# A change to a kernel

A Trainium2 kernel in Tile for eight cores. Each change is traced through the code before it is run; then its result is given, and at the end why.

## The inputs

From the reference program:

~~~python
kernel_name = 'mk_seq_postln_d1_jaxref_r8_846206'
~~~

The reference program's inputs, by name, type and shape, before any split over the cores:

~~~text
L0_attn_X: bfloat16 [2, 1024, 256]
L0_attn_ln_g: bfloat16 [256]
L0_attn_ln_b: bfloat16 [256]
L0_attn_Wq: bfloat16 [256, 256]
L0_attn_bq: bfloat16 [256]
L0_attn_Wk: bfloat16 [256, 256]
L0_attn_bk: bfloat16 [256]
L0_attn_Wv: bfloat16 [256, 256]
L0_attn_bv: bfloat16 [256]
L0_attn_Wo: bfloat16 [256, 256]
L0_attn_bo: bfloat16 [256]
L0_ffn_U: bfloat16 [8, 256, 64]
L0_ffn_V: bfloat16 [8, 64, 256]
L0_ffn_W1: bfloat16 [256, 256]
L0_ffn_b1: bfloat16 [256]
L0_ffn_W2: bfloat16 [256, 8]
L0_ffn_b2: bfloat16 [8]
~~~

## The kernel

This version passes the check below.

~~~python
import concourse.bass as bass
import concourse.tile as tile
from concourse import mybir
F32 = mybir.dt.float32
BF16 = mybir.dt.bfloat16
I32 = mybir.dt.int32
ALU = mybir.AluOpType
ACTF = mybir.ActivationFunctionType
AX = mybir.AxisListType
SHIFT = 33.0
FB_ENGINES = (mybir.EngineType.PE, mybir.EngineType.DVE, mybir.EngineType.Activation, mybir.EngineType.Pool, mybir.EngineType.SP)
NEG = -1.0e30
SUM_MIN, SUM_MAX = 1.0e-32, 1.0e36
ALL_OK = 0x45000000
def input_shard_spec():
    return {"L0_attn_X": ("core_a", None, None)}
def kernel(tc, ins, outs):
    nc = tc.nc
    X = ins["L0_attn_X"]
    out = outs[0]
    with tc.sbuf_pool(name="cst", bufs=1) as cst, tc.sbuf_pool(name="wk", bufs=2) as wk, \
            tc.sbuf_pool(name="pp", bufs=6) as pp, \
            tc.psum_pool(name="ps_s", bufs=2) as ps_s, tc.psum_pool(name="ps_m", bufs=2) as ps_m, \
            tc.psum_pool(name="ps_a", bufs=2) as ps_a, \
            tc.manual_schedule(engines={mybir.EngineType.PE, mybir.EngineType.Pool, mybir.EngineType.DVE, mybir.EngineType.Activation}):
        def T(shape, dt, name):
            return cst.tile(shape, dt, name=name)
        x2 = X[0, :, :]
        xT = [T([128, 2, 512], BF16, "xT%d" % n) for n in range(2)]
        xr = [T([128, 4, 256], BF16, "xr%d" % n) for n in range(2)]
        xo = T([128, 2, 1, 256], BF16, "xo")
        wq = T([128, 2, 256], BF16, "wq")
        wkk = T([128, 2, 256], BF16, "wkk")
        wv = T([128, 2, 256], BF16, "wv")
        wo = T([128, 2, 256], BF16, "wo")
        w1 = T([128, 2, 256], BF16, "w1")
        w2 = T([128, 2, 8], BF16, "w2")
        u_sb = T([128, 2, 8, 64], BF16, "u_sb")
        vT = T([128, 2, 512], BF16, "vT")
        g = T([128, 2], BF16, "g")
        b = T([128, 2], BF16, "b")
        bq = T([128, 2], BF16, "bq")
        bv = T([128, 2], BF16, "bv")
        b1 = T([128, 2], BF16, "b1")
        bo = T([1, 256], BF16, "bo")
        b2 = T([1, 8], BF16, "b2")
        def wap(n):
            return ins[n].rearrange("(t p) e -> p t e", p=128)
        def vap(n):
            return ins[n].rearrange("(t p) -> p t", p=128)
        def xr_load(n):
            nc.scalar.dma_start(out=xr[n][:], in_=x2[512 * n:512 * (n + 1), :].rearrange("(t p) d -> p t d", p=128))
        nc.gpsimd.dma_start(out=g[:], in_=vap("L0_attn_ln_g"))
        xr_load(0)
        nc.sync.dma_start(out=wkk[:], in_=wap("L0_attn_Wk"))
        nc.sync.dma_start_transpose(out=xT[0][:], in_=x2[0:512, :])
        nc.scalar.dma_start(out=wq[:], in_=wap("L0_attn_Wq"))
        nc.scalar.dma_start(out=wv[:], in_=wap("L0_attn_Wv"))
        nc.scalar.preload_act_table_set("natural_log_exp_and_others")
        onesb = T([128, 128], BF16, "onesb")
        ident = T([128, 128], BF16, "ident")
        cen = T([128, 2, 128], BF16, "cen")
        negt = T([128, 132], BF16, "negt")
        Lw = T([128, 132], BF16, "Lw")
        L = T([128, 128], BF16, "L")
        W01 = T([128, 132], BF16, "W01")
        M01 = T([128, 32], BF16, "M01")
        pidx = T([128, 1], I32, "pidx")
        m_eo = T([128, 2], F32, "m_eo")
        eps = T([128, 1], F32, "eps")
        vp = T([128, 8, 8, 48], BF16, "vp")
        gf = T([128, 2], F32, "gf")
        gd = T([128, 2], BF16, "gd")
        gq = T([128, 2, 256], BF16, "gq")
        gv = T([128, 2, 256], BF16, "gv")
        nc.vector.memset(onesb[:], 1.0)
        nc.vector.memset(cen[:, 1, :], -1.0 / 256)
        nc.vector.memset(eps[:], 1e-5)
        nc.gpsimd.iota(pidx[:], pattern=[[0, 1]], base=0, channel_multiplier=1)
        nc.gpsimd.affine_select(out=ident[:], in_=onesb[:], pattern=[[-1, 128]], compare_op=ALU.is_equal,
                                fill=0.0, base=0, channel_multiplier=1)
        nc.gpsimd.dma_start(out=b[:], in_=vap("L0_attn_ln_b"))
        nc.gpsimd.dma_start(out=bq[:], in_=vap("L0_attn_bq"))
        nc.gpsimd.tensor_scalar(out=cen[:, 0, :], in0=ident[:], scalar1=-1.0 / 256, scalar2=None, op0=ALU.add)
        nc.gpsimd.memset(negt[:], NEG)
        for r in range(4):
            nc.gpsimd.affine_select(out=Lw[32 * r:32 * r + 32, :], in_=negt[32 * r:32 * r + 32, :], pattern=[[1, 132]],
                                    compare_op=ALU.is_gt, fill=0.0, base=-3, channel_multiplier=-4)
        nc.gpsimd.memset(vp[:, 0:4, :, 16:32], 1.0)
        nc.gpsimd.dma_start(out=bv[:], in_=vap("L0_attn_bv"))
        nc.gpsimd.dma_start(out=b1[:], in_=vap("L0_ffn_b1"))
        nc.gpsimd.memset(vp[:, 4:8, :, 16:32], 1.0)
        nc.gpsimd.memset(W01[:], 1.0)
        nc.gpsimd.affine_select(out=W01[:], in_=W01[:], pattern=[[1, 132]], compare_op=ALU.is_ge, fill=0.0, base=0, channel_multiplier=-1)
        nc.gpsimd.dma_start(out=bo[:], in_=ins["L0_attn_bo"][:].unsqueeze(0))
        nc.gpsimd.dma_start(out=w2[:], in_=wap("L0_ffn_W2"))
        nc.gpsimd.dma_start(out=b2[:], in_=ins["L0_ffn_b2"][:].unsqueeze(0))
        Mw = T([128, 516], F32, "Mw")
        nc.gpsimd.memset(Mw[:], NEG)
        nc.gpsimd.affine_select(out=Mw[:], in_=Mw[:], pattern=[[1, 516]], compare_op=ALU.is_gt, fill=0.0, base=-3, channel_multiplier=-4)
        b1f = T([128, 2], F32, "b1f")
        nc.gpsimd.tensor_copy(out=b1f[:], in_=b1[:])
        xr_load(1)
        nc.sync.dma_start_transpose(out=xT[1][:], in_=x2[512:1024, :])
        nc.sync.dma_start(out=wo[:], in_=wap("L0_attn_Wo"))
        pid_sp = nc.sync.partition_id()
        c_sp = pid_sp % 4
        nc.sync.dma_start(
            out=xo[:],
            in_=x2.rearrange("(h p c) d -> p h c d", h=2, c=4)[:, :, bass.ds(c_sp, 1), :],
        )
        for t in range(2):
            nc.sync.dma_start(out=u_sb[:, t, :, :], in_=ins["L0_ffn_U"].rearrange("k (t p) r -> t p k r", p=128)[t])
        nc.sync.dma_start(out=w1[:], in_=wap("L0_ffn_W1"))
        nc.sync.dma_start_transpose(out=vT[:], in_=ins["L0_ffn_V"].rearrange("k r d -> (k r) d"))
        st = T([128, 8, 6], F32, "st")
        mv = T([128, 8, 2], F32, "mv")
        rk = T([128, 8], F32, "rk")
        rhi = T([128, 8], BF16, "rhi")
        rlo = T([128, 8], BF16, "rlo")
        lnv = T([128, 8], F32, "lnv")
        def stats_dve(ts):
            for t in ts:
                nc.vector.bn_stats(out=st[:, t, :], in_=xr[t // 4][:, t % 4, :])
        def aggr_dve(ts):
            for t in ts:
                nc.vector.bn_aggr(out=mv[:, t, :], in_=st[:, t, :])
        def stats_act(n):
            s = slice(4 * n, 4 * n + 4)
            nc.scalar.activation(out=lnv[:, s], in_=mv[:, s, 1], func=ACTF.Ln, bias=eps[:, 0:1])
            nc.scalar.activation(out=rk[:, s], in_=lnv[:, s], func=ACTF.Exp, scale=-0.5)
        def split(n):
            s = slice(4 * n, 4 * n + 4)
            nc.vector.tensor_copy(out=rhi[:, s], in_=rk[:, s])
            nc.vector.tensor_tensor(out=rlo[:, s], in0=rk[:, s], in1=rhi[:, s], op=ALU.subtract)
        def stile():
            return ps_s.tile([128, 2, 512], F32, name="s")
        def mtile(shape, dt=F32):
            return ps_m.tile(shape, dt, name="m")
        def atile():
            return ps_a.tile([128, 512], F32, name="acc")
        ck = T([128, 2, 256], BF16, "ck")
        cq = T([128, 2, 256], BF16, "cq")
        cv = T([128, 2, 256], BF16, "cv")
        kT = T([128, 2, 1024], BF16, "kT")
        qm = T([128, 2, 2, 256], BF16, "qm")
        cqv = T([128, 2], F32, "cqv")
        pbv = T([128, 2], F32, "pbv")
        cvb = T([128, 2], BF16, "cvb")
        def rB(n, p):
            for i in range(2):
                for t in range(4):
                    nc.tensor.matmul(p[:, 128 * t:128 * (t + 1)],
                                     lhsT=(rhi, rlo)[i][:, 4 * n + t:4 * n + t + 1].broadcast_to([128, 128]), rhs=ident[:],
                                     start=i == 0 and t == 0, stop=i == 1, skip_group_check=True)
        def kmm(n, T_, dst):
            for kt in range(2):
                nc.tensor.matmul(dst, lhsT=ck[:, kt, 128 * T_:128 * (T_ + 1)], rhs=xT[n][:, kt, :], start=kt == 0, stop=kt == 1)
        def qmm(h, T_, dst):
            for kt in range(2):
                nc.tensor.matmul(dst, lhsT=cq[:, kt, 128 * T_:128 * (T_ + 1)],
                                 rhs=xT[h][:, kt, :].rearrange("p (i c) -> p c i", c=4)[:, bass.ds(c_pe, 1), :],
                                 start=kt == 0, stop=kt == 1)
        def vmm(t, dst):
            for kt in range(2):
                nc.tensor.matmul(dst, lhsT=xT[t // 4][:, kt, 128 * (t % 4):128 * (t % 4 + 1)], rhs=cv[:, kt, :],
                                 start=kt == 0, stop=kt == 1)
        def vevac(t, src, eng):
            dst = vp[:, t, :, :].rearrange("p a (e x) -> p a e x", x=16)[:, :, 0:3:2, :]
            src = src.rearrange("p (a e d) -> p a e d", e=2, d=16)
            if eng is nc.scalar:
                nc.scalar.mul(out=dst, in_=src, mul=rk[:, t:t + 1])
            else:
                eng.tensor_scalar(out=dst, in0=src, scalar1=rk[:, t:t + 1], scalar2=None, op0=ALU.mult)
        def qevac(h, T_, q, rbs):
            qt = wk.tile([128, 1, 128], F32, name="qt")
            rown = rbs.rearrange("p (i c) -> p c i", c=4)[:, bass.ds(c_dve, 1), :]
            nc.vector.tensor_tensor(out=qt[:], in0=q, in1=rown, op=ALU.mult)
            for e in range(2):
                nc.vector.tensor_scalar(out=qm[:, T_, e, 128 * h:128 * (h + 1)], in0=qt[:, 0, :], scalar1=cqv[:, T_:T_ + 1],
                                        scalar2=m_eo[:, e:e + 1], op0=ALU.add, op1=ALU.mult)
        def dummy(dst, n, width=512):
            for _ in range(n):
                nc.tensor.matmul(dst[:, 0:width], lhsT=onesb[:], rhs=onesb[:, 0:1].broadcast_to([128, width]), start=True, stop=True)
        if True:
            sA, sB = stile(), stile()
            dummy(sA[:, 1, :], 10)
            pid_pe = nc.tensor.partition_id()
            c_pe = pid_pe % 4
            pid_dve = nc.vector.partition_id()
            c_dve = pid_dve % 4
            nc.vector.tensor_scalar(out=pidx[:], in0=pidx[:], scalar1=16, scalar2=None, op0=ALU.bitwise_and)
            nc.vector.tensor_scalar(out=m_eo[:, 0:1], in0=pidx[:], scalar1=0.0, scalar2=None, op0=ALU.is_equal)
            nc.vector.tensor_scalar(out=m_eo[:, 1:2], in0=pidx[:], scalar1=0.0, scalar2=None, op0=ALU.is_gt)
            nc.vector.tensor_copy(out=gf[:], in_=g[:])
            nc.vector.tensor_scalar(out=gd[:], in0=g[:], scalar1=1.0 / 256, scalar2=None, op0=ALU.mult)
            pc_k = atile()
            for kt in range(2):
                nc.tensor.matmul(pc_k[:, 0:256], lhsT=gd[:, kt:kt + 1].broadcast_to([128, 128]), rhs=wkk[:, kt, :],
                                 start=kt == 0, stop=kt == 1)
            dummy(sA[:, 1, :], 3)
            stats_dve(range(4))
            aggr_dve(range(4))
            def center(dst, src, ps):
                pc = ps.rearrange("p (m e) -> p m e", m=2)
                for mt in range(2):
                    for kt in range(2):
                        nc.tensor.matmul(pc[:, mt, :], lhsT=cen[:, 0 if mt == kt else 1, :], rhs=src[:, kt, :],
                                         start=kt == 0, stop=kt == 1)
                nc.scalar.copy(out=dst[:], in_=pc)
            for t in range(2):
                nc.scalar.mul(out=gq[:, t, :], in_=wq[:, t, :], mul=gf[:, t:t + 1])
            stats_act(0)
            for t in range(2):
                nc.vector.scalar_tensor_tensor(out=ck[:, t, :], in0=wkk[:, t, :], scalar=gf[:, t:t + 1], in1=pc_k[:, 0:256],
                                               op0=ALU.mult, op1=ALU.subtract)
            center(cq, gq, sA[:, 0, :])
            split(0)
            for t in range(2):
                nc.vector.tensor_scalar(out=gv[:, t, :], in0=wv[:, t, :], scalar1=gf[:, t:t + 1], scalar2=None, op0=ALU.mult)
            pb = mtile([128, 4])
            for i, w in enumerate((wq, wv)):
                for T_ in range(2):
                    for kt in range(2):
                        nc.tensor.matmul(pb[:, 2 * i + T_:2 * i + T_ + 1], lhsT=w[:, kt, 128 * T_:128 * (T_ + 1)], rhs=b[:, kt:kt + 1],
                                         start=kt == 0, stop=kt == 1)
            rb0, rbs0 = atile(), T([128, 512], F32, "rbs0")
            rB(0, rb0)
            nc.scalar.copy(out=rbs0[:], in_=rb0[:])
            kmm(0, 0, sB[:, 0, :])
            pq0 = atile()
            pq0v = pq0[:, 0:256].rearrange("p (t i) -> p t i", t=2)
            for T_ in range(2):
                qmm(0, T_, pq0v[:, T_:T_ + 1, :])
            pcv = mtile([128, 512])
            center(cv, gv, pcv[:])
            nc.vector.tensor_copy(out=L[:].unsqueeze(1), in_=Lw[:, bass.ds(3 - c_dve, 128)].unsqueeze(1))
            nc.vector.tensor_tensor(out=cqv[:], in0=pb[:, 0:2], in1=bq[:], op=ALU.add)
            nc.vector.tensor_copy(out=pbv[:], in_=pb[:, 2:4])
            stats_dve(range(4, 5))
            nc.vector.tensor_tensor(out=kT[:, 0, 0:512], in0=sB[:, 0, :], in1=rbs0[:], op=ALU.mult)
            qevac(0, 0, pq0v[:, 0:1, :], rbs0[:])
            kt1 = mtile([128, 512])
            kmm(0, 1, kt1[:])
            pv = {}
        def f_m01():
            nc.vector.tensor_copy(out=M01[:].unsqueeze(2),
                                  in_=W01[:, bass.ds(c_dve, 128)].rearrange("p (x c) -> p x c", c=4)[:, :, 0:1])
        def f_mask(k):
            def f():
                for o, w in ((0, 128), (224, 64)):
                    blk = P_t[k][:, :, o:o + 2 * w].rearrange("p r (s x) -> p r s x", s=2)[:, :, :, 0:32]
                    nc.gpsimd.tensor_tensor(out=blk, in0=blk, in1=M01[:].unsqueeze(1).unsqueeze(1).broadcast_to([128, 4, 2, 32]), op=ALU.mult)
            return f
        def f_kq1():
            nc.vector.tensor_tensor(out=kT[:, 1, 0:512], in0=kt1[:], in1=rbs0[:], op=ALU.mult)
            qevac(0, 1, pq0v[:, 1:2, :], rbs0[:])
        def f_vm(t):
            def f():
                if t % 2 == 0:
                    pv[t // 2] = mtile([128, 2, 256])
                vmm(t, pv[t // 2][:, t % 2, :])
            return f
        def f_ve(t):
            return lambda: vevac(t, pv[t // 2][:, t % 2, :], nc.vector)
        def f_st():
            stats_dve(range(5, 8))
            aggr_dve(range(4, 8))
        def f_act1():
            stats_act(1)
        def f_split():
            split(1)
        uT = T([128, 4, 256], BF16, "uT")
        rbs1 = T([128, 512], F32, "rbs1")
        pq1 = []
        def f_qmm1():
            pq1.append(mtile([128, 2, 128]))
            for T_ in range(2):
                qmm(1, T_, pq1[0][:, T_:T_ + 1, :])
        def f_rb1():
            nc.vector.tensor_tensor(out=cvb[:], in0=pbv[:], in1=bv[:], op=ALU.add)
            p = atile()
            rB(1, p)
            nc.vector.tensor_copy(out=rbs1[:], in_=p[:])
        def f_q1(T_):
            return lambda: qevac(1, T_, pq1[0][:, T_:T_ + 1, :], rbs1[:])
        xob = T([128, 2, 256], BF16, "xob")
        def f_cbo():
            p = mtile([128, 512])
            for T_ in range(2):
                nc.tensor.matmul(p[:, 0:256], lhsT=cvb[:, T_:T_ + 1].broadcast_to([128, 128]), rhs=wo[:, T_, :], start=T_ == 0, stop=False)
            nc.tensor.matmul(p[:, 0:256], lhsT=onesb[0:1, :], rhs=bo[:], start=False, stop=True)
            nc.vector.tensor_tensor(out=xob[:], in0=xo[:, :, 0, :], in1=p[:, 0:256].unsqueeze(1).broadcast_to([128, 2, 256]), op=ALU.add)
        def f_k1(T_):
            def f():
                pk = mtile([128, 512])
                kmm(1, T_, pk[:])
                nc.vector.tensor_tensor(out=kT[:, T_, 512:1024], in0=pk[:], in1=rbs1[:], op=ALU.mult)
            return f
        def f_v1(tt):
            def f():
                pv = mtile([128, 2, 256])
                for j in range(2):
                    vmm(2 * tt + j, pv[:, j, :])
                for j in range(2):
                    vevac(2 * tt + j, pv[:, j, :], nc.vector)
            return f
        def f_u(jj):
            def f():
                pu = mtile([128, 2, 256], BF16)
                for j in range(2):
                    for dt in range(2):
                        nc.tensor.transpose(pu[:, j, 128 * dt:128 * (dt + 1)],
                                            u_sb[:, dt, 4 * jj + 2 * j:4 * jj + 2 * j + 2, :].rearrange("p k r -> p (k r)"), ident[:])
                nc.vector.tensor_copy(out=uT[:, 2 * jj:2 * jj + 2, :], in_=pu[:])
            return f
        yo = [T([128, 256], BF16, "y0"), T([128, 256], BF16, "y1")]
        avs = [T([128, 2, 128], BF16, "av%d" % h) for h in range(2)]
        recs = [T([128, 2, 2, 4], F32, "rec%d" % h) for h in range(2)]
        pairs = []
        order = [(0, T_, e, 0) for T_ in range(2) for e in range(2)]
        order += [(1, T_, e, c) for c in range(2) for T_ in range(2) for e in range(2)]
        for h, T_, e, c in order:
            segs, off = [], 0
            for t in range(4 * c, 4 * c + 4):
                c0 = 32 * (t - 4 * h) if t // 4 == h else 0
                segs.append((t, c0, 128 - c0, off))
                off += 128 - c0
            pairs.append((h, T_, e, segs, off, e == 0 and c == 0, e == 1 and c == h))
        S_t, P_t, acc_t = {}, {}, {}
        PE_MASK = {11}
        def dum(n, width=256):
            def f():
                if (0, 0) not in acc_t:
                    acc_t[0, 0] = atile()
                for _ in range(n):
                    nc.tensor.matmul(acc_t[0, 0][:, 256:256 + width], lhsT=onesb[:], rhs=onesb[:, 0:1].broadcast_to([128, width]), start=True, stop=True)
            return f
        def emit_S(k, rp):
            h, T_, e, segs, width, first, last = pairs[k]
            if rp == 0:
                P_t[k] = pp.tile([128, 4, 512], BF16, name="P")
            S = stile()
            for (t, c0, w, off) in segs:
                diag = t // 4 == h and k in PE_MASK
                for rr in range(2):
                    r = 2 * rp + rr
                    nc.tensor.matmul(S[:, rr, off:off + w], lhsT=kT[32 * r:32 * r + 32, T_, 128 * t:128 * (t + 1)],
                                     rhs=qm[32 * r:32 * r + 32, T_, e, 128 * h + c0:128 * h + c0 + w],
                                     start=True, stop=not diag, skip_group_check=True)
                if diag:
                    for rr in range(2):
                        r = 2 * rp + rr
                        nc.tensor.matmul(S[:, rr, off:off + 32], lhsT=L[32 * r:32 * r + 32, :],
                                         rhs=ident[32 * r:32 * r + 32, 32 * r:32 * r + 32], start=False, stop=True,
                                         skip_group_check=True)
            nc.scalar.activation(out=P_t[k][:, 2 * rp:2 * rp + 2, 0:width], in_=S[:, :, 0:width], func=ACTF.Exp,
                                 scale=0.25, bias=-SHIFT)
        def emit_PV(k):
            h, T_, e, segs, width, first, last = pairs[k]
            if first and (h, T_) not in acc_t:
                acc_t[h, T_] = atile()
            acc = acc_t[h, T_]
            P = P_t[k]
            for (t, c0, w, off) in segs:
                for r in range(4):
                    nc.tensor.matmul(acc[32 * r:32 * r + 32, 128 * e + c0:128 * e + c0 + w],
                                     lhsT=vp[:, t, 4 * T_ + r, 16 * e:16 * e + 32], rhs=P[:, r, off:off + w],
                                     start=first and t == 0, stop=True, skip_group_check=True, tile_position=(0, 32 * r))
        def fin(h, T_):
            def f():
                acc = acc_t[h, T_]
                tt = wk.tile([128, 288], F32, name="tt")
                avn = wk.tile([128, 4, 2, 16], BF16, name="avn")
                rec = recs[h][:, T_, :, :]
                nc.vector.transpose(out=tt[:, 0:256], in_=acc[:, 0:256])
                nc.vector.reciprocal(out=rec, in_=tt[:, 16:240].rearrange("p (e x) -> p e x", e=2)[:, :, 0:97:32])
                nc.vector.tensor_tensor(out=avn[:].rearrange("p b e d -> p e b d"),
                                        in0=tt[:].rearrange("p (e x) -> p e x", e=2)[:, :, 0:128].rearrange("p e (b x) -> p e b x", x=32)[:, :, :, 0:16],
                                        in1=rec.unsqueeze(3).broadcast_to([128, 2, 4, 16]), op=ALU.mult)
                nc.vector.transpose(out=avs[h][:, T_, :], in_=avn[:].rearrange("p b e d -> p (b e d)"))
            return f
        def ln_tiles(nm):
            return wk.tile([128, 2], F32, name=nm + "m"), wk.tile([128, 1], F32, name=nm + "r")
        def ln_a(src, mr, nm, bias):
            s6 = wk.tile([128, 6], F32, name=nm + "s")
            l = wk.tile([128, 1], F32, name=nm + "l")
            nc.vector.bn_stats(out=s6[:], in_=src)
            nc.vector.bn_aggr(out=mr[0][:], in_=s6[:])
            nc.scalar.activation(out=l[:], in_=mr[0][:, 1:2], func=ACTF.Ln, bias=bias)
            nc.scalar.activation(out=mr[1][:], in_=l[:], func=ACTF.Exp, scale=-0.5)
        def ln_b(src, mr, dst):
            nc.vector.tensor_scalar(out=dst, in0=src, scalar1=mr[0][:, 0:1], scalar2=mr[1][:, 0:1],
                                    op0=ALU.subtract, op1=ALU.mult)
        shares = {}
        def tail(h, redo=False, share=None):
            def pm(big=False):
                if h == 1 and big and not redo:
                    return stile()[:, 0, :]
                return mtile([128, 512])[:]
            po = pm(True)[:, 0:256]
            x1 = wk.tile([128, 256], BF16, name="x1")
            x1T = wk.tile([128, 2, 128], BF16, name="x1T")
            hT = wk.tile([128, 2, 128], BF16, name="hT")
            nm = wk.tile([128, 1], F32, name="nm")
            ex = wk.tile([128, 8], BF16, name="ex")
            es = wk.tile([128, 1], F32, name="es")
            vxs = wk.tile([128, 512], F32, name="vxs")
            ee = wk.tile([128, 1], F32, name="ee")
            x1e = wk.tile([128, 256], BF16, name="x1e")
            vx = wk.tile([128, 4, 128], BF16, name="vx")
            mr1 = ln_tiles("l1")
            mr2 = share[1] if share else ln_tiles("l2")
            def s0():
                nc.tensor.matmul(po, lhsT=ident[:], rhs=xob[:, h, :], start=True, stop=False)
            def s1():
                for T_ in range(2):
                    nc.tensor.matmul(po, lhsT=avs[h][:, T_, :], rhs=wo[:, T_, :], start=False, stop=T_ == 1)
                ln_a(po, mr1, "l1", eps[:, 0:1])
            def s1b():
                ln_b(po, mr1, x1[:])
            def s2():
                pt = mtile([128, 2, 128], BF16)
                for dt in range(2):
                    nc.tensor.transpose(pt[:, dt, :], x1[:, 128 * dt:128 * (dt + 1)], ident[:])
                nc.vector.tensor_copy(out=x1T[:], in_=pt[:])
            def s3():
                ph = [pm(True)[:, 0:128], pm()[:, 0:128]]
                for mt in range(2):
                    for kt in range(2):
                        nc.tensor.matmul(ph[mt], lhsT=w1[:, kt, 128 * mt:128 * (mt + 1)], rhs=x1T[:, kt, :],
                                         start=kt == 0, stop=kt == 1)
                    if h == 1 and mt == 1:
                        nc.scalar.activation(out=hT[:, mt, :], in_=ph[mt], func=ACTF.Relu, bias=b1f[:, mt:mt + 1])
                    else:
                        nc.vector.tensor_scalar(out=hT[:, mt, :], in0=ph[mt], scalar1=b1f[:, mt:mt + 1], scalar2=0.0,
                                                op0=ALU.add, op1=ALU.max)
            def s4():
                pl = mtile([128, 8])
                nc.tensor.matmul(pl[:], lhsT=onesb[0:1, :], rhs=b2[:], start=True, stop=False)
                for mt in range(2):
                    nc.tensor.matmul(pl[:], lhsT=hT[:, mt, :], rhs=w2[:, mt, :], start=False, stop=mt == 1)
                pvx = pm(True)
                for j in range(4):
                    for kt in range(2):
                        nc.tensor.matmul(pvx[:, 128 * j:128 * (j + 1)], lhsT=vT[:, kt, 128 * j:128 * (j + 1)], rhs=x1T[:, kt, :],
                                         start=kt == 0, stop=kt == 1)
                nc.vector.tensor_reduce(out=nm[:], in_=pl[:], axis=AX.X, op=ALU.max, negate=True)
                nc.scalar.activation(out=ex[:], in_=pl[:], func=ACTF.Exp, bias=nm[:])
                if h == 0:
                    nc.vector.tensor_copy(out=vxs[:], in_=pvx)
                else:
                    nc.scalar.copy(out=vxs[:], in_=pvx)
                nc.vector.tensor_reduce(out=es[:], in_=ex[:], axis=AX.X, op=ALU.add)
                nc.vector.tensor_scalar(out=x1e[:], in0=x1[:], scalar1=es[:], scalar2=None, op0=ALU.mult)
                nc.vector.scalar_tensor_tensor(out=ee[:], in0=es[:], scalar=1e-5, in1=es[:], op0=ALU.mult, op1=ALU.mult)
            peb = []
            def s5():
                p = mtile([128, 512])
                peb.append(p)
                for k in range(8):
                    nc.tensor.matmul(p[64 * (k % 2):64 * (k % 2) + 64, 128 * (k // 2):128 * (k // 2 + 1)],
                                     lhsT=ex[:, k:k + 1].broadcast_to([128, 64]),
                                     rhs=ident[:], start=True, stop=True, skip_group_check=True)
                for jj in range(2):
                    nc.vector.tensor_tensor(out=vx[:, 2 * jj:2 * jj + 2, :].rearrange("p a b -> p (a b)"),
                                            in0=p[:, 256 * jj:256 * (jj + 1)], in1=vxs[:, 256 * jj:256 * (jj + 1)], op=ALU.mult)
            def s6():
                pf = share[0] if share else pm(True)[:, 0:256]
                if not redo or h == 0:
                    shares[h] = (pf, mr2)
                nc.tensor.matmul(pf, lhsT=ident[:], rhs=x1e[:], start=True, stop=False)
                for j in range(4):
                    nc.tensor.matmul(pf, lhsT=vx[:, j, :], rhs=uT[:, j, :], start=False, stop=j == 3)
                ln_a(pf, mr2, "l2", ee[:, 0:1])
            def s7():
                ln_b(shares[h][0], mr2, yo[h][:])
            return [s0, s1, s1b, s2, s3, s4, s5, s6, s7]
        ok = [T([128, 2, 2, 4], BF16, "ok%d" % h) for h in range(2)]
        okn = [T([1, 1], F32, "okn%d" % h) for h in range(2)]
        flag = {}
        def guard(h, T_):
            def f():
                a = wk.tile([128, 2, 4], F32, name="ga")
                c = wk.tile([128, 2, 4], F32, name="gc")
                rec = recs[h][:, T_, :, :]
                nc.gpsimd.tensor_scalar(out=a[:], in0=rec, scalar1=1.0 / SUM_MAX, scalar2=None, op0=ALU.is_ge)
                nc.gpsimd.tensor_scalar(out=c[:], in0=rec, scalar1=1.0 / SUM_MIN, scalar2=None, op0=ALU.is_le)
                nc.gpsimd.tensor_tensor(out=ok[h][:, T_, :, :], in0=a[:], in1=c[:], op=ALU.mult)
            return f
        def guard_sum(h):
            def f():
                p = mtile([1, 16])
                nc.tensor.matmul(p[:], lhsT=onesb[:, 0:1], rhs=ok[h][:].rearrange("p a b c -> p (a b c)"), start=True, stop=True)
                nc.vector.tensor_reduce(out=okn[h][:], in_=p[:], axis=AX.X, op=ALU.add)
            return f
        def load_flag(h):
            def f():
                flag[h] = nc.values_load(okn[h][:].bitcast(I32), engines=FB_ENGINES, min_val=0, max_val=ALL_OK,
                                         skip_runtime_bounds_check_because="the count of a 0/1 tile lies in its bounds")
            return f
        xnm, xsm, xP, xPT = T([128, 1], F32, "xnm"), T([128, 1], F32, "xsm"), T([128, 2, 512], BF16, "xP"), T([128, 4, 128], BF16, "xPT")
        xq, xV = T([128, 4, 128], BF16, "xq"), T([128, 8, 224], BF16, "xV")
        xS, mk = T([128, 2, 512], F32, "xS"), T([128, 512], F32, "mk")
        qflat = qm[:].rearrange("p t e i -> p (t e) i")
        vflat = vp[:].rearrange("p t a x -> p t (a x)")
        def exact(h):
            n = 512 * (h + 1)
            xSf, xPf = xS[:].rearrange("p a b -> p (a b)")[:, 0:n], xP[:].rearrange("p a b -> p (a b)")[:, 0:n]
            nc.vector.tensor_copy(out=mk[:].unsqueeze(1), in_=Mw[:, bass.ds(3 - c_dve, 512)].unsqueeze(1))
            nc.vector.memset(avs[h][:], 0.0)
            nc.vector.memset(xq[:], 0.0)
            with tc.For_i(0, 4, 1) as i:
                T_ = i // 2
                acc = atile()
                for r in range(4):
                    R = slice(32 * r, 32 * r + 32)
                    nc.vector.tensor_copy(out=xq[R, r:r + 1, :], in_=qflat[R, bass.ds(i, 1), 128 * h:128 * h + 128])
                nc.vector.tensor_copy(out=xV[:, 0:4 * h + 4, 0:176], in_=vflat[:, 0:4 * h + 4, bass.ds(192 * T_ + 16 * (i % 2), 176)])
                nc.vector.memset(xV[:, 0:4 * h + 4, bass.ds(16 - 16 * (i % 2), 192)].rearrange("p t (r x) -> p t r x", x=48)[:, :, :, 0:16], 0.0)
                for r in range(4):
                    R = slice(32 * r, 32 * r + 32)
                    for c in range(h + 1):
                        S = mtile([128, 512])
                        nc.tensor.matmul(S[:].unsqueeze(1), lhsT=xq[:, r, :], rhs=kT[:, bass.ds(T_, 1), 512 * c:512 * c + 512],
                                         start=True, stop=True)
                        if c == h:
                            nc.vector.tensor_tensor(out=xS[:, c, :], in0=S[:], in1=mk[:], op=ALU.add)
                        else:
                            nc.vector.tensor_copy(out=xS[:, c, :], in_=S[:])
                    nc.vector.tensor_reduce(out=xnm[:], in_=xSf, axis=AX.X, op=ALU.max, negate=True)
                    nc.vector.tensor_scalar(out=xnm[:], in0=xnm[:], scalar1=0.25, scalar2=None, op0=ALU.mult)
                    nc.scalar.activation(out=xPf, in_=xSf, func=ACTF.Exp, scale=0.25, bias=xnm[:])
                    nc.vector.tensor_reduce(out=xsm[:], in_=xPf, axis=AX.X, op=ALU.add)
                    nc.vector.reciprocal(out=xsm[:], in_=xsm[:])
                    nc.vector.tensor_scalar(out=xPf, in0=xPf, scalar1=xsm[:], scalar2=None, op0=ALU.mult)
                    for c in range(h + 1):
                        pt = mtile([128, 4, 128], BF16)
                        for j in range(4):
                            nc.tensor.transpose(pt[:, j, :], xP[:, c, 128 * j:128 * (j + 1)], ident[:])
                        nc.vector.tensor_copy(out=xPT[:], in_=pt[:])
                        for j in range(4):
                            nc.tensor.matmul(acc[R, 0:128], lhsT=xV[:, 4 * c + j, 48 * r:48 * r + 32],
                                             rhs=xPT[:, j, :], start=c == 0 and j == 0, stop=c == h and j == 3,
                                             skip_group_check=True, tile_position=(0, 32 * r))
                av = avs[h][:, bass.ds(T_, 1), :]
                nc.vector.tensor_tensor(out=av, in0=acc[:, 0:128].unsqueeze(1), in1=av, op=ALU.add)
        tails = {}
        def start_tail(h, n):
            def f():
                tails[h] = tail(h)
                for i in range(n):
                    tails[h][i]()
            return f
        def st_(h, i):
            return lambda: tails[h][i]()
        def f_dummy(n, width=512):
            def f():
                d = mtile([128, 512])
                dummy(d, n, width)
            return f
        def fallback(h, n):
            load_flag(h)()
            with tc.If(flag[h] < ALL_OK, preferred_fallthrough_block=False):
                exact(h)
                ts = tail(h, True, shares[1] if h else None)
                for i in range(n):
                    ts[i]()
        ev = [T([128, 8, 256], BF16, "ev0"), T([128, 8, 256], BF16, "ev1")]
        def gather(h):
            with tc.collective(replica_groups=[list(range(8))], shared_outs=[ev[h][:]], sems=1) as cc:
                inc = cc.remote_dma_broadcast_einops(ev[h][:], yo[h][:], remote_sem=cc.sems[0], repeat="R p f -> S p R f")
                cc.wait_inc(cc.sems[0], inc, acquire=[ev[h][:]])
            dst = out.rearrange("b (h p c) d -> h p b (c d)", h=2, p=128, c=4)[h]
            (nc.sync if h == 0 else nc.scalar).dma_start(out=dst, in_=ev[h][:].rearrange("p (b c) d -> p b (c d)", b=2))
        def S(k, rp):
            return lambda: emit_S(k, rp)
        def PV(k):
            return lambda: emit_PV(k)
        seq = [dum(4), S(0, 0), S(0, 1), f_m01, f_mask(0), f_st, f_kq1, f_vm(0), dum(1), S(1, 0), f_vm(1), S(1, 1), f_act1, f_mask(1), f_split, f_ve(0), f_ve(1), dum(3),
               S(2, 0), f_qmm1, S(2, 1), f_mask(2), dum(1), f_rb1, f_q1(0),
               S(3, 0), dum(2), S(3, 1), f_mask(3), f_vm(2), f_vm(3), f_ve(2), f_ve(3), dum(3),
               S(4, 0), dum(2), S(4, 1), f_q1(1), dum(2), PV(0), dum(1),
               S(5, 0), PV(1), fin(0, 0), guard(0, 0), S(5, 1), PV(2), PV(3), fin(0, 1), guard(0, 1),
               S(6, 0), f_k1(0), S(6, 1), PV(4), f_cbo,
               S(7, 0), f_k1(1), S(7, 1), PV(5), f_v1(2), guard_sum(0),
               S(8, 0), PV(6), S(8, 1), f_mask(8), f_v1(3), start_tail(0, 2),
               S(9, 0), PV(7), S(9, 1), f_mask(9), f_u(0), st_(0, 2),
               S(10, 0), PV(8), S(10, 1), f_mask(10), f_u(1), st_(0, 3),
               S(11, 0), PV(9), fin(1, 0), guard(1, 0), S(11, 1), st_(0, 4), PV(10), st_(0, 5), start_tail(1, 1), PV(11), fin(1, 1), guard(1, 1), st_(0, 6), st_(0, 7), st_(0, 8)]
        for f in seq:
            f()
        tails[1][1]()
        fallback(0, 9)
        gather(0)
        tails[1][2]()
        tails[1][3]()
        guard_sum(1)()
        tails[1][4]()
        tails[1][5]()
        tails[1][6]()
        tails[1][7]()
        fallback(1, 8)
        tails[1][8]()
        gather(1)
~~~

## The check

Each version is built for the chip and then run in the instruction-level simulator with its race detector on. The run must end, and the outputs must be finite and agree with the reference within bounds. A version can fail by a data race, a semaphore race, a deadlock, NaN or inf, wrong values, a read of memory that it has not written, or a refusal by the build. The simulator fills memory that was never written with NaN and refuses most reads of bytes that still belong to an earlier tile. Tile gives a tile its slot at its first write; tiles of one tag take their slots in the order in which the code first writes them, while other ready work may be reordered; a deadlock over slots is found when the kernel is built.

## Change 1, to the kernel above

~~~diff
--- before.py
+++ after.py
@@ -382,11 +382,12 @@
             return f
         def ln_tiles(nm):
             return wk.tile([128, 2], F32, name=nm + "m"), wk.tile([128, 1], F32, name=nm + "r")
-        def ln_a(src, mr, nm, bias):
+        def ln_s(src, mr, nm):
             s6 = wk.tile([128, 6], F32, name=nm + "s")
-            l = wk.tile([128, 1], F32, name=nm + "l")
             nc.vector.bn_stats(out=s6[:], in_=src)
             nc.vector.bn_aggr(out=mr[0][:], in_=s6[:])
+        def ln_a(mr, nm, bias):
+            l = wk.tile([128, 1], F32, name=nm + "l")
             nc.scalar.activation(out=l[:], in_=mr[0][:, 1:2], func=ACTF.Ln, bias=bias)
             nc.scalar.activation(out=mr[1][:], in_=l[:], func=ACTF.Exp, scale=-0.5)
         def ln_b(src, mr, dst):
@@ -398,7 +399,7 @@
                 if h == 1 and big and not redo:
                     return stile()[:, 0, :]
                 return mtile([128, 512])[:]
-            po = pm(True)[:, 0:256]
+            pos_ = {}
             x1 = wk.tile([128, 256], BF16, name="x1")
             x1T = wk.tile([128, 2, 128], BF16, name="x1T")
             hT = wk.tile([128, 2, 128], BF16, name="hT")
@@ -412,13 +413,17 @@
             mr1 = ln_tiles("l1")
             mr2 = share[1] if share else ln_tiles("l2")
             def s0():
+                po = pos_["o"] = pm(True)[:, 0:256]
                 nc.tensor.matmul(po, lhsT=ident[:], rhs=xob[:, h, :], start=True, stop=False)
             def s1():
+                po = pos_["o"]
                 for T_ in range(2):
                     nc.tensor.matmul(po, lhsT=avs[h][:, T_, :], rhs=wo[:, T_, :], start=False, stop=T_ == 1)
-                ln_a(po, mr1, "l1", eps[:, 0:1])
+                ln_s(po, mr1, "l1")
+            def s1a():
+                ln_a(mr1, "l1", eps[:, 0:1])
             def s1b():
-                ln_b(po, mr1, x1[:])
+                ln_b(pos_["o"], mr1, x1[:])
             def s2():
                 pt = mtile([128, 2, 128], BF16)
                 for dt in range(2):
@@ -436,46 +441,48 @@
                         nc.vector.tensor_scalar(out=hT[:, mt, :], in0=ph[mt], scalar1=b1f[:, mt:mt + 1], scalar2=0.0,
                                                 op0=ALU.add, op1=ALU.max)
             def s4():
-                pl = mtile([128, 8])
+                pl = pos_["l"] = mtile([128, 8])
                 nc.tensor.matmul(pl[:], lhsT=onesb[0:1, :], rhs=b2[:], start=True, stop=False)
                 for mt in range(2):
                     nc.tensor.matmul(pl[:], lhsT=hT[:, mt, :], rhs=w2[:, mt, :], start=False, stop=mt == 1)
-                pvx = pm(True)
+                pvx = pos_["vx"] = pm(True)
                 for j in range(4):
                     for kt in range(2):
                         nc.tensor.matmul(pvx[:, 128 * j:128 * (j + 1)], lhsT=vT[:, kt, 128 * j:128 * (j + 1)], rhs=x1T[:, kt, :],
                                          start=kt == 0, stop=kt == 1)
-                nc.vector.tensor_reduce(out=nm[:], in_=pl[:], axis=AX.X, op=ALU.max, negate=True)
-                nc.scalar.activation(out=ex[:], in_=pl[:], func=ACTF.Exp, bias=nm[:])
-                if h == 0:
-                    nc.vector.tensor_copy(out=vxs[:], in_=pvx)
-                else:
-                    nc.scalar.copy(out=vxs[:], in_=pvx)
+            def s4n():
+                nc.vector.tensor_reduce(out=nm[:], in_=pos_["l"][:], axis=AX.X, op=ALU.max, negate=True)
+                nc.scalar.activation(out=ex[:], in_=pos_["l"][:], func=ACTF.Exp, bias=nm[:])
+                nc.scalar.copy(out=vxs[:], in_=pos_["vx"])
+            def s4e():
                 nc.vector.tensor_reduce(out=es[:], in_=ex[:], axis=AX.X, op=ALU.add)
                 nc.vector.tensor_scalar(out=x1e[:], in0=x1[:], scalar1=es[:], scalar2=None, op0=ALU.mult)
                 nc.vector.scalar_tensor_tensor(out=ee[:], in0=es[:], scalar=1e-5, in1=es[:], op0=ALU.mult, op1=ALU.mult)
-            peb = []
             def s5():
-                p = mtile([128, 512])
-                peb.append(p)
+                p = pos_["e"] = mtile([128, 512])
                 for k in range(8):
                     nc.tensor.matmul(p[64 * (k % 2):64 * (k % 2) + 64, 128 * (k // 2):128 * (k // 2 + 1)],
                                      lhsT=ex[:, k:k + 1].broadcast_to([128, 64]),
                                      rhs=ident[:], start=True, stop=True, skip_group_check=True)
+            def s5v():
                 for jj in range(2):
                     nc.vector.tensor_tensor(out=vx[:, 2 * jj:2 * jj + 2, :].rearrange("p a b -> p (a b)"),
-                                            in0=p[:, 256 * jj:256 * (jj + 1)], in1=vxs[:, 256 * jj:256 * (jj + 1)], op=ALU.mult)
+                                            in0=pos_["e"][:, 256 * jj:256 * (jj + 1)], in1=vxs[:, 256 * jj:256 * (jj + 1)], op=ALU.mult)
             def s6():
                 pf = share[0] if share else pm(True)[:, 0:256]
+                pos_["f"] = pf
                 if not redo or h == 0:
                     shares[h] = (pf, mr2)
                 nc.tensor.matmul(pf, lhsT=ident[:], rhs=x1e[:], start=True, stop=False)
                 for j in range(4):
                     nc.tensor.matmul(pf, lhsT=vx[:, j, :], rhs=uT[:, j, :], start=False, stop=j == 3)
-                ln_a(pf, mr2, "l2", ee[:, 0:1])
+            def s6s():
+                ln_s(pos_["f"], mr2, "l2")
+            def s6a():
+                ln_a(mr2, "l2", ee[:, 0:1])
             def s7():
                 ln_b(shares[h][0], mr2, yo[h][:])
-            return [s0, s1, s1b, s2, s3, s4, s5, s6, s7]
+            return dict(s0=s0, s1=s1, s1a=s1a, s1b=s1b, s2=s2, s3=s3, s4=s4, s4n=s4n, s4e=s4e, s5=s5, s5v=s5v, s6=s6, s6s=s6s, s6a=s6a, s7=s7)
         ok = [T([128, 2, 2, 4], BF16, "ok%d" % h) for h in range(2)]
         okn = [T([1, 1], F32, "okn%d" % h) for h in range(2)]
         flag = {}
@@ -546,26 +553,26 @@
                 av = avs[h][:, bass.ds(T_, 1), :]
                 nc.vector.tensor_tensor(out=av, in0=acc[:, 0:128].unsqueeze(1), in1=av, op=ALU.add)
         tails = {}
-        def start_tail(h, n):
-            def f():
-                tails[h] = tail(h)
-                for i in range(n):
-                    tails[h][i]()
-            return f
-        def st_(h, i):
-            return lambda: tails[h][i]()
+        def t_(h, *names):
+            def f():
+                if h not in tails:
+                    tails[h] = tail(h)
+                for n in names:
+                    tails[h][n]()
+            return f
         def f_dummy(n, width=512):
             def f():
                 d = mtile([128, 512])
                 dummy(d, n, width)
             return f
-        def fallback(h, n):
+        def fallback(h):
             load_flag(h)()
             with tc.If(flag[h] < ALL_OK, preferred_fallthrough_block=False):
                 exact(h)
                 ts = tail(h, True, shares[1] if h else None)
-                for i in range(n):
-                    ts[i]()
+                for n in ts:
+                    if h == 0 or n != "s7":
+                        ts[n]()
         ev = [T([128, 8, 256], BF16, "ev0"), T([128, 8, 256], BF16, "ev1")]
         def gather(h):
             with tc.collective(replica_groups=[list(range(8))], shared_outs=[ev[h][:]], sems=1) as cc:
@@ -581,25 +588,17 @@
                S(2, 0), f_qmm1, S(2, 1), f_mask(2), dum(1), f_rb1, f_q1(0),
                S(3, 0), dum(2), S(3, 1), f_mask(3), f_vm(2), f_vm(3), f_ve(2), f_ve(3), dum(3),
                S(4, 0), dum(2), S(4, 1), f_q1(1), dum(2), PV(0), dum(1),
-               S(5, 0), PV(1), fin(0, 0), guard(0, 0), S(5, 1), PV(2), PV(3), fin(0, 1), guard(0, 1),
-               S(6, 0), f_k1(0), S(6, 1), PV(4), f_cbo,
-               S(7, 0), f_k1(1), S(7, 1), PV(5), f_v1(2), guard_sum(0),
-               S(8, 0), PV(6), S(8, 1), f_mask(8), f_v1(3), start_tail(0, 2),
-               S(9, 0), PV(7), S(9, 1), f_mask(9), f_u(0), st_(0, 2),
-               S(10, 0), PV(8), S(10, 1), f_mask(10), f_u(1), st_(0, 3),
-               S(11, 0), PV(9), fin(1, 0), guard(1, 0), S(11, 1), st_(0, 4), PV(10), st_(0, 5), start_tail(1, 1), PV(11), fin(1, 1), guard(1, 1), st_(0, 6), st_(0, 7), st_(0, 8)]
+               S(5, 0), PV(1), fin(0, 0), guard(0, 0), S(5, 1), PV(2),
+               S(6, 0), PV(3), fin(0, 1), guard(0, 1), S(6, 1), f_k1(0), PV(4),
+               S(7, 0), f_k1(1), PV(5), S(7, 1), f_v1(2),
+               S(8, 0), PV(6), S(8, 1), f_mask(8), f_v1(3),
+               S(9, 0), PV(7), f_cbo, S(9, 1), f_mask(9), t_(0, "s0", "s1"), guard_sum(0),
+               S(10, 0), PV(8), f_u(0), t_(0, "s1a"), S(10, 1), f_mask(10), t_(0, "s1b", "s2"), f_u(1),
+               S(11, 0), PV(9), fin(1, 0), guard(1, 0), t_(0, "s3"), S(11, 1), PV(10), t_(1, "s0"), t_(0, "s4", "s4n"),
+               PV(11), fin(1, 1), guard(1, 1), t_(0, "s4e"), t_(1, "s1"), t_(0, "s5"), t_(1, "s1a"), t_(0, "s5v"),
+               t_(1, "s1b"), t_(0, "s6"), t_(1, "s2"), t_(0, "s6s", "s6a"), t_(1, "s3"), t_(0, "s7"), guard_sum(1),
+               t_(1, "s4"), lambda: fallback(0), lambda: gather(0), t_(1, "s4n", "s4e", "s5", "s5v", "s6", "s6s", "s6a"),
+               lambda: fallback(1), t_(1, "s7")]
         for f in seq:
             f()
-        tails[1][1]()
-        fallback(0, 9)
-        gather(0)
-        tails[1][2]()
-        tails[1][3]()
-        guard_sum(1)()
-        tails[1][4]()
-        tails[1][5]()
-        tails[1][6]()
-        tails[1][7]()
-        fallback(1, 8)
-        tails[1][8]()
         gather(1)
~~~

### Trace

1. Hunks in order.
 a. `ln_a` is split into `ln_s` (DVE `bn_stats`, `bn_aggr`) and `ln_a` (two ACT instructions). Tiles `s6`, `l`, `mr` in `wk`.
 b. `po = pm(True)[:, 0:256]` moves from `tail` into `s0`, kept in `pos_["o"]`; `s1`, `s1b` use it. Tag `m` for h=0, tag `s` for h=1 outside the redo.
 c. `s4` is split into `s4` (PE only), `s4n` (reads `pl`, `pvx`) and `s4e`. `vxs` is always copied on ACT.
 d. `s5`/`s5v` and `s6`/`s6s`/`s6a` are split alike; `tail` returns a dict.
 e. `start_tail`, `st_` become `t_`; `fallback(h)` iterates the dict, skipping "s7" for h=1.
 f. The order of `seq` changes: `f_cbo`, `guard_sum`, both tails, `fallback`, `gather` are interleaved.

2. PSUM space. `ps_s` holds two tiles of [128,2,512] F32, 4 KiB each, so 4 banks. `ps_m` holds 2 slots of one bank, `ps_a` 2 slots of one bank. The total is 8 banks, unchanged. No more than two `m` tiles may be live at once. PE, Pool, DVE and ACT are under `tc.manual_schedule`, so each runs in code order.

3. New names. `pos_["o"]` is set in `s0`, before `s1` and `s1b`. `pos_["l"]` and `pos_["vx"]` are set in `s4` before `s4n`; `pos_["e"]` in `s5` before `s5v`; `pos_["f"]` in `s6` before `s6s`. The dict is made per `tail()` call, so the redo tail does not share it. `s7` reads `shares[h][0]`; the redo for h=0 overwrites `shares[0]` before its own `s7`. For h=1 the redo writes `share[0]`, and the outer `s7` reads the same `shares[1]`. Names are sound.

4. Operands. `nc.scalar.copy(out=vxs[:], in_=pos_["vx"])` reads fp32 PSUM on ACT into SBUF. The PSUM page allows ScalarE any read dtype, so this is legal. `ee` is written in `s4e`, before `s6a`; `x1e` likewise before `s6`. `vx` comes in `s5v`, before `s6`.

5. Does `f_cbo`, now after `PV(7)`, still precede readers of `xob`? `t_(0, "s0", "s1")` follows in the same row, after S(9, 1). Closed. `avs[0]` is complete: `fin(0, 1)` stands in the row of S(6, 0). `uT` comes from `f_u(0)` and `f_u(1)`, both before `t_(0, "s6")`.

6. Tag `s`. S(11,0) and S(11,1) take the two slots, and their exponentials release them. `t_(1, "s0")` takes one for po of tail 1, held until `s1b`. `t_(1, "s3")` takes the other for `ph[0]`, released by its DVE read. `t_(1, "s4")` takes one for `pvx`, free because `s1b` of tail 1 has passed. Tail 1's `s6` takes the second. At most two are live.

7. Tag `acc`. `acc(0,0)` is released by `fin(0, 0)` before PV(4) starts `acc(1,0)`. `fin(0, 1)` precedes PV(6), which starts `acc(1,1)`. By the fallbacks all four have been read by `fin`, so `exact` has a slot.

8. Tag `m` in the main stream. `po` of tail 0 is live from `s0` to `s1b`. Meanwhile `guard_sum(0)` and `f_u(0)` use the other slot one after another. `s2` and `f_u(1)` follow. Then `s3`, whose `ph[0]` is read before `ph[1]` is written. `s4` writes `pl` and `pvx`: two live, both read by `s4n`. `s5` writes `p`, read by `s5v`. `s6` takes `pf`, and `s2` of tail 1 and `ph[1]` use the other slot. `t_(0, "s7")` frees `pf`. `guard_sum(1)` takes and frees one. Up to here two suffice.

9. Next in the list: `t_(1, "s4"), lambda: fallback(0), lambda: gather(0), t_(1, "s4n", ...`. Tail 1's `s4` runs `pl = pos_["l"] = mtile([128, 8])`, in tag `m` whatever h is, and PE writes it. Its only readers are the `tensor_reduce` and Exp in `s4n`, which the code issues after the whole of `fallback(0)`. So one `m` slot is held across the If. How many does `fallback(0)` need?

10. `exact(0)`: `S = mtile(...)` is written and copied into `xS` before `pt` is written; `pt` is copied to `xPT` before the next. One live at a time. One free slot is enough here.

11. The redo tail, `tail(0, True, None)`. `pm(True)` tests `h == 1 and big and not redo`; h is 0, so every `pm` is an `mtile`. `s0` to `s1b`: `po`, one live. `s2`: `pt`, one. `s3`: `ph[0]` is written and read, then `ph[1]`; a slot is given at first write, so one suffices. `s4`: PE writes `pl`, taking the only free slot, then writes `pvx = pos_["vx"] = pm(True)`, a second `mtile`. The reads of this `pl` are in the redo's `s4n`, after `pvx` in code.

12. Live `m` tiles at the first `pvx` matmul of the redo: tail 1's `pl`, the redo's `pl`, and `pvx` wanting a third slot of two. The redo's `pl` is freed only after its own `tensor_reduce` and Exp. Does anything make those wait for `pvx`? DVE and ACT could run them ahead of PE's `pvx` matmuls: `tensor_reduce` needs only `pl`, and `ex` needs `nm`. Nothing in them needs `pvx`. So a release of the redo's `pl` could come before `pvx` is given a slot, if engines alone decide.

13. Correction of the bare count of step 12: what matters is whether PE's wait closes a cycle. PE stalls on the first `pvx` matmul; DVE runs `tensor_reduce` on `pl`, ACT runs Exp, `pl` is released, and PE goes on. The `scalar.copy` of `pvx` comes after Exp on ACT. No cycle arises in the redo's `s4`, given that each engine's order alone is fixed. The same holds in the main tail.

14. Then `s5`: `p` is written by PE after `ex`; its slot frees when `pvx` is copied to `vxs`. `pvx` is read before that on ACT, so `p` gets the slot. `s6`: the reads of `p` in `s5v` need nothing from `pf`, so `p` can be released first. `s7` reads `pf`. One slot serves throughout, as releases need only earlier or independent instructions.

15. Does the If itself touch tail 1's `pl`? It is a discrete unit, but the held slot is simply not reused inside. After it `s4n` reads the intact `pl`, and `pvx` in tag `s`, which `fallback(0)` does not use.

16. `wk` with two slots per name. Tail 1's `x1` is live across `fallback(0)`, since its `s4e` comes later; the redo's `x1` takes the slot of tail 0, last read in `s4e`. `mr2` of tail 0 ends at `s7`. Tail 1's `nm`, `ex`, `vxs`, `es` are first written after the redo's, which are then done. For `fallback(1)`, `share[1]` is tail 1's `mr2`, and pf stays in tag `s`. `l1m` of tail 1 is read by `s1b` before. No shortage.

17. `pp`: six slots. S(6, 0) comes when P3 to P6 are pending; the lag is smaller than before. `PV(3)` after S(6,0) reads `P_t[3]`, still held.

18. Collective order: `gather(0)` follows `fallback(0)`, so `yo[0]` is final. `guard_sum(1)` follows `guard(1, 1)`. `fallback(1)` follows `s6a`, whose `mr2` it may overwrite before `t_(1, "s7")`. ACT's Ln/Exp values and order per tail are the same arithmetic.

19. Weighing. The riskiest access is tail 1's `pl`, held in one of two `m` slots across `fallback(0)`. Step 13 closes it only if `pl` of the redo can be freed while PE waits for `pvx`; the reads `in_=pos_["l"][:]` need nothing from `pvx`. Against it stands how slots are decided at build: first writes are placed in code order, yet other ready work may go ahead, so DVE and ACT can proceed. The forecast is a pass, with a slot deadlock in the redo's `s4` as the chief remaining risk.

Verdict before the run: it passes the check (chance of passing: 60 in 100).

### Result

The version deadlocked.

~~~text
concourse.bass_interp.DeadlockException: Deadlock detected!
Tile m_1127 (needed by I-1104, BassTileConditionalBlock from kernel.py::570) is waiting for a slot of tag 'm' (without tag= or offset=, a tile's tag is its name) of pool 'ps_m' (bufs=2); only 1 of that tag's slots is held (by m_1084), but this control-flow block can't start until as many are free as its body uses.
If the tiles on a line above must be live at the same time, raise bufs= for their tag or give some of them another tag.
Core 0, ins I-1285, InstRemoteDMABroadcastHostgenTriggerAnt from kernel.py::578 deadlocked waiting for instruction I-1104, BassTileConditionalBlock from kernel.py::570 to start in instruction I-1285
Core 0, ins I-1286, InstRegisterAlu from kernel.py::578 deadlocked waiting for instruction I-1285, InstRemoteDMABroadcastHostgenTriggerAnt from kernel.py::578 to start in instruction I-1286
Core 0, ins I-1287, InstRemoteDMABroadcastHostgenTriggerAnt from kernel.py::579 deadlocked waiting for instruction I-1283, InstTensorScalarPtr from kernel.py::394 to complete in instruction I-1287
Core 0, ins I-1287, InstRemoteDMABroadcastHostgenTriggerAnt from kernel.py::579 deadlocked waiting for instruction I-1285, InstRemoteDMABroadcastHostgenTriggerAnt from kernel.py::578 to complete in instruction I-1287
Core 0, ins I-1287, InstRemoteDMABroadcastHostgenTriggerAnt from kernel.py::579 deadlocked waiting for instruction I-1286, InstRegisterAlu from kernel.py::578 to start in instruction I-1287
Core 0, ins I-1288, InstRemoteWaitInc from kernel.py::580 deadlocked waiting for instruction I-1287, InstRemoteDMABroadcastHostgenTriggerAnt from kernel.py::579 to complete in instruction I-1288
Core 0, ins I-1288, InstRemoteWaitInc from kernel.py::580 deadlocked waiting for instruction I-1285, InstRemoteDMABroadcastHostgenTriggerAnt from kernel.py::578 to start in instruction I-1288
[cut]
~~~

## Trying a fix

The message says that the conditional block I-1104 cannot start: m_1127, which it needs, waits for tag 'm' (bufs=2), and m_1084 holds one slot. That holder is likely tail 1's `pl`: `t_(1, "s4")` writes it before `fallback(0)`, and its only readers stand in `s4n`, after `gather(0)`. The redo's `s4` uses two 'm' tiles, `pl` and `pvx`, and the block must find both free on entry. Step 13 counts releases inside the body, which come too late. The reordered `seq` set this off. Both reads of `pl` must precede the If, so `s4n` moves in front of it, which keeps `s4` early. At `fallback(1)` no 'm' tile is held: `pf` is in tag 's'. The message is cut after I-1288.

~~~diff
--- before.py
+++ after.py
@@ -598,5 +598,5 @@
                PV(11), fin(1, 1), guard(1, 1), t_(0, "s4e"), t_(1, "s1"), t_(0, "s5"), t_(1, "s1a"), t_(0, "s5v"),
                t_(1, "s1b"), t_(0, "s6"), t_(1, "s2"), t_(0, "s6s", "s6a"), t_(1, "s3"), t_(0, "s7"), guard_sum(1),
-               t_(1, "s4"), lambda: fallback(0), lambda: gather(0), t_(1, "s4n", "s4e", "s5", "s5v", "s6", "s6s", "s6a"),
+               t_(1, "s4", "s4n"), lambda: fallback(0), lambda: gather(0), t_(1, "s4e", "s5", "s5v", "s6", "s6s", "s6a"),
                lambda: fallback(1), t_(1, "s7")]
         for f in seq:
~~~

With `s4n` in front, tail 1's `pl` is released before the If, so both 'm' slots are free. Now `ex` and `vxs` of tail 1 are held across it, one of two `wk` slots each; tail 0's were last read in `s5` and `s5v`, so the redo gets the other. `x1` is already held that way. The remaining risk is a second fault in the reordered tails or at `fallback(1)`, which the build had not reached. Chance of passing: 85 in 100.

The patched version passed the check.

The run confirms that with `t_(1, "s4", "s4n")` the block starts, and that no second fault shows; it was not run on a chip. "Both reads of `pl` must precede the If" is too strong: writing `pl` after the If, with `s4`, would also leave the slot free. The patch cures the fault for the check. It gives up having tail 1's `s4n` behind `gather(0)`; `s4` stays early.

## Why change 1 failed

The deciding rule comes from the message: "this control-flow block can't start until as many are free as its body uses". A slot that is held by a tile the block does not touch, and that only later code can release, therefore blocks the whole body when fewer slots are left than it uses, whatever the order inside it. The first kernel was protected because `tails[1][5]()`, its `s4`, wrote and read its own `pl` after `fallback(0, 9)`, so no `m` tile crossed the block.

On a chip. The build stops while the instructions are being ordered, so no program exists and nothing reaches a chip.

The trace in hindsight. The forecast went wrong where step 15 goes from "the held slot is simply not reused inside" to "After it `s4n` reads the intact `pl`", without asking whether the block can start. Step 9 had found the right tile held across the If, but steps 10 to 14 then counted slots inside the body as if its writes could take them one at a time while other engines released them. That assumes that the block may start with one slot free.

The printed lines gave the warning: `bufs=2`, and a body whose `s4` writes two `m` tiles, `pl` and `pvx`, so its demand is two beside one held slot. Tail 1's readers are listed after `lambda: fallback(0)` on engines held to code order, so they could not free that slot first.

Step 13's argument that PE, DVE and ACT could pass a slot between them concerns the inside of a body that never starts. Step 19 rested on it and looked for the deadlock in the redo's `s4`, not at the entry to the block. The patched version leaves the body as it was and changes only what is held at its entry.

Step 17's "the lag is smaller than before" is false too: at S(6, 0) four `P` tiles are pending, P3 to P6, where the first kernel had three. Four fit in the six slots of `pp`, so the result does not turn on it.

To carry over. When a tile is written before a `tc.If` or another control-flow block, is not used inside it and still has reads after it, subtract the slots of that tag held by such tiles from `bufs` and compare the rest with the number of slots of that tag that the block's body uses, since the block cannot start with fewer.
